# Streaming the pair weights through a 64-unit SBUF ring, and a deeper product ring with a later reduction

A Trainium2 kernel in raw Bass, reviewed for correctness before it was run.

## The reference

~~~python
import numpy as np
import jax
import jax.numpy as jnp
def _softmax(x, axis=-1):
    return jax.nn.softmax(x, axis=axis)
def _gelu(x):
    return jax.nn.gelu(x, approximate=True)
def _silu(x):
    return jax.nn.silu(x)
def _sigmoid(x):
    return jax.nn.sigmoid(x)
def _layernorm(x, axis=-1, eps=1e-05):
    m = jnp.mean(x, axis=axis, keepdims=True)
    v = jnp.var(x, axis=axis, keepdims=True)
    return (x - m) / jnp.sqrt(v + eps)
def _scatter_add(tgt, idx, src, axis=0):
    return tgt.at[idx].add(src)
def _segment_sum(src, seg, n):
    return jax.ops.segment_sum(src, seg, n)
kernel_name = 'mk_dlrm_tower_d1_rec_r8_a99a77'
def setup_inputs(seed: int=0):
    np.random.seed(seed)
    _w = jnp.asarray
    def _rec_inputs():
        import jax
        import jax.numpy as jnp
        _tk = jax.random.key(seed)
        dense_ctx = jax.random.normal(jax.random.fold_in(_tk, 190), (2048, 16), jnp.float32)
        ids = jnp.stack([jax.random.randint(jax.random.fold_in(_tk, 200 + f), (2048,), 0, v, jnp.int32) for f, v in enumerate([125000, 1000, 1000, 1000, 12500, 1250, 12500, 1250, 1250, 1000, 1000, 125000, 12500, 125000, 12500, 1000, 1000, 12500, 12500, 12500, 1250, 12500, 1000, 1000, 1250, 1000, 1000, 1000, 1250, 1250, 1250, 1000])], axis=1)
        tbl_0 = 0.05 * jax.random.normal(jax.random.fold_in(_tk, 500 + 0), (125000, 64), jnp.float32)
        tbl_1 = 0.05 * jax.random.normal(jax.random.fold_in(_tk, 500 + 1), (1000, 64), jnp.float32)
        tbl_2 = 0.05 * jax.random.normal(jax.random.fold_in(_tk, 500 + 2), (1000, 64), jnp.float32)
        tbl_3 = 0.05 * jax.random.normal(jax.random.fold_in(_tk, 500 + 3), (1000, 64), jnp.float32)
        tbl_4 = 0.05 * jax.random.normal(jax.random.fold_in(_tk, 500 + 4), (12500, 64), jnp.float32)
        tbl_5 = 0.05 * jax.random.normal(jax.random.fold_in(_tk, 500 + 5), (1250, 64), jnp.float32)
        tbl_6 = 0.05 * jax.random.normal(jax.random.fold_in(_tk, 500 + 6), (12500, 64), jnp.float32)
        tbl_7 = 0.05 * jax.random.normal(jax.random.fold_in(_tk, 500 + 7), (1250, 64), jnp.float32)
        tbl_8 = 0.05 * jax.random.normal(jax.random.fold_in(_tk, 500 + 8), (1250, 64), jnp.float32)
        tbl_9 = 0.05 * jax.random.normal(jax.random.fold_in(_tk, 500 + 9), (1000, 64), jnp.float32)
        tbl_10 = 0.05 * jax.random.normal(jax.random.fold_in(_tk, 500 + 10), (1000, 64), jnp.float32)
        tbl_11 = 0.05 * jax.random.normal(jax.random.fold_in(_tk, 500 + 11), (125000, 64), jnp.float32)
        tbl_12 = 0.05 * jax.random.normal(jax.random.fold_in(_tk, 500 + 12), (12500, 64), jnp.float32)
        tbl_13 = 0.05 * jax.random.normal(jax.random.fold_in(_tk, 500 + 13), (125000, 64), jnp.float32)
        tbl_14 = 0.05 * jax.random.normal(jax.random.fold_in(_tk, 500 + 14), (12500, 64), jnp.float32)
        tbl_15 = 0.05 * jax.random.normal(jax.random.fold_in(_tk, 500 + 15), (1000, 64), jnp.float32)
        tbl_16 = 0.05 * jax.random.normal(jax.random.fold_in(_tk, 500 + 16), (1000, 64), jnp.float32)
        tbl_17 = 0.05 * jax.random.normal(jax.random.fold_in(_tk, 500 + 17), (12500, 64), jnp.float32)
        tbl_18 = 0.05 * jax.random.normal(jax.random.fold_in(_tk, 500 + 18), (12500, 64), jnp.float32)
        tbl_19 = 0.05 * jax.random.normal(jax.random.fold_in(_tk, 500 + 19), (12500, 64), jnp.float32)
        tbl_20 = 0.05 * jax.random.normal(jax.random.fold_in(_tk, 500 + 20), (1250, 64), jnp.float32)
        tbl_21 = 0.05 * jax.random.normal(jax.random.fold_in(_tk, 500 + 21), (12500, 64), jnp.float32)
        tbl_22 = 0.05 * jax.random.normal(jax.random.fold_in(_tk, 500 + 22), (1000, 64), jnp.float32)
        tbl_23 = 0.05 * jax.random.normal(jax.random.fold_in(_tk, 500 + 23), (1000, 64), jnp.float32)
        tbl_24 = 0.05 * jax.random.normal(jax.random.fold_in(_tk, 500 + 24), (1250, 64), jnp.float32)
        tbl_25 = 0.05 * jax.random.normal(jax.random.fold_in(_tk, 500 + 25), (1000, 64), jnp.float32)
        tbl_26 = 0.05 * jax.random.normal(jax.random.fold_in(_tk, 500 + 26), (1000, 64), jnp.float32)
        tbl_27 = 0.05 * jax.random.normal(jax.random.fold_in(_tk, 500 + 27), (1000, 64), jnp.float32)
        tbl_28 = 0.05 * jax.random.normal(jax.random.fold_in(_tk, 500 + 28), (1250, 64), jnp.float32)
        tbl_29 = 0.05 * jax.random.normal(jax.random.fold_in(_tk, 500 + 29), (1250, 64), jnp.float32)
        tbl_30 = 0.05 * jax.random.normal(jax.random.fold_in(_tk, 500 + 30), (1250, 64), jnp.float32)
        tbl_31 = 0.05 * jax.random.normal(jax.random.fold_in(_tk, 500 + 31), (1000, 64), jnp.float32)
        _rk = jax.random.fold_in(_tk, 7)
        W_top1 = 0.0441942 * jax.random.normal(jax.random.fold_in(_tk, 801), (512, 512), jnp.float32)
        W_top2 = 0.0441942 * jax.random.normal(jax.random.fold_in(_tk, 802), (512, 256), jnp.float32)
        W_top3 = 0.0625 * jax.random.normal(jax.random.fold_in(_tk, 803), (256, 1), jnp.float32)
        b_top1 = jnp.zeros((512,), jnp.float32)
        b_top2 = jnp.zeros((256,), jnp.float32)
        return (dense_ctx, ids, tbl_0, tbl_1, tbl_2, tbl_3, tbl_4, tbl_5, tbl_6, tbl_7, tbl_8, tbl_9, tbl_10, tbl_11, tbl_12, tbl_13, tbl_14, tbl_15, tbl_16, tbl_17, tbl_18, tbl_19, tbl_20, tbl_21, tbl_22, tbl_23, tbl_24, tbl_25, tbl_26, tbl_27, tbl_28, tbl_29, tbl_30, tbl_31, W_top1, b_top1, W_top2, b_top2, W_top3)
    dense_ctx, ids, tbl_0, tbl_1, tbl_2, tbl_3, tbl_4, tbl_5, tbl_6, tbl_7, tbl_8, tbl_9, tbl_10, tbl_11, tbl_12, tbl_13, tbl_14, tbl_15, tbl_16, tbl_17, tbl_18, tbl_19, tbl_20, tbl_21, tbl_22, tbl_23, tbl_24, tbl_25, tbl_26, tbl_27, tbl_28, tbl_29, tbl_30, tbl_31, W_top1, b_top1, W_top2, b_top2, W_top3 = _rec_inputs()
    def _L0_rec_setup():
        import jax, jax.numpy as jnp
        import numpy as np
        FIELDS = 32
        EMBED = 64
        BATCH = 1024
        PAIR = FIELDS * (FIELDS - 1) // 2
        def _pair_ids(fields):
            pairs = np.array([(i, j) for i in range(fields - 1) for j in range(i + 1, fields)], dtype=np.int32)
            return (jnp.asarray(pairs[:, 0]), jnp.asarray(pairs[:, 1]))
        key = jax.random.key(seed)
        k1, k2 = jax.random.split(key)
        inputs = jax.random.normal(k1, (BATCH, FIELDS, EMBED), dtype=jnp.float32)
        w = 0.05 * jax.random.normal(k2, (PAIR, EMBED, EMBED), dtype=jnp.float32)
        return {'inputs': inputs, 'w': w}
    _L0_rec_all = _L0_rec_setup()
    _L0_rec_in = {k: v for k, v in _L0_rec_all.items() if k in ('w',)}
    del _L0_rec_all
    return {'dense_ctx': dense_ctx, 'ids': ids, 'tbl_0': tbl_0, 'tbl_1': tbl_1, 'tbl_2': tbl_2, 'tbl_3': tbl_3, 'tbl_4': tbl_4, 'tbl_5': tbl_5, 'tbl_6': tbl_6, 'tbl_7': tbl_7, 'tbl_8': tbl_8, 'tbl_9': tbl_9, 'tbl_10': tbl_10, 'tbl_11': tbl_11, 'tbl_12': tbl_12, 'tbl_13': tbl_13, 'tbl_14': tbl_14, 'tbl_15': tbl_15, 'tbl_16': tbl_16, 'tbl_17': tbl_17, 'tbl_18': tbl_18, 'tbl_19': tbl_19, 'tbl_20': tbl_20, 'tbl_21': tbl_21, 'tbl_22': tbl_22, 'tbl_23': tbl_23, 'tbl_24': tbl_24, 'tbl_25': tbl_25, 'tbl_26': tbl_26, 'tbl_27': tbl_27, 'tbl_28': tbl_28, 'tbl_29': tbl_29, 'tbl_30': tbl_30, 'tbl_31': tbl_31, 'W_top1': W_top1, 'b_top1': b_top1, 'W_top2': W_top2, 'b_top2': b_top2, 'W_top3': W_top3, 'L0_rec_w': _L0_rec_in['w']}
def reference(dense_ctx, ids, tbl_0, tbl_1, tbl_2, tbl_3, tbl_4, tbl_5, tbl_6, tbl_7, tbl_8, tbl_9, tbl_10, tbl_11, tbl_12, tbl_13, tbl_14, tbl_15, tbl_16, tbl_17, tbl_18, tbl_19, tbl_20, tbl_21, tbl_22, tbl_23, tbl_24, tbl_25, tbl_26, tbl_27, tbl_28, tbl_29, tbl_30, tbl_31, W_top1, b_top1, W_top2, b_top2, W_top3, L0_rec_w):
    import jax
    import jax.numpy as jnp
    def _L0_rec_ref(inputs, w):
        import jax, jax.numpy as jnp
        import numpy as np
        FIELDS = 32
        EMBED = 64
        BATCH = 1024
        PAIR = FIELDS * (FIELDS - 1) // 2
        def _pair_ids(fields):
            pairs = np.array([(i, j) for i in range(fields - 1) for j in range(i + 1, fields)], dtype=np.int32)
            return (jnp.asarray(pairs[:, 0]), jnp.asarray(pairs[:, 1]))
        ids_x, ids_y = _pair_ids(FIELDS)
        p = inputs[:, ids_x, :]
        q = inputs[:, ids_y, :]
        pw = jnp.einsum('bpi,pij->bpj', p, w)
        out = jnp.einsum('bpj,bpj->bp', pw, q)
        return out
    e = jnp.stack([tbl_0[ids[:, 0]], tbl_1[ids[:, 1]], tbl_2[ids[:, 2]], tbl_3[ids[:, 3]], tbl_4[ids[:, 4]], tbl_5[ids[:, 5]], tbl_6[ids[:, 6]], tbl_7[ids[:, 7]], tbl_8[ids[:, 8]], tbl_9[ids[:, 9]], tbl_10[ids[:, 10]], tbl_11[ids[:, 11]], tbl_12[ids[:, 12]], tbl_13[ids[:, 13]], tbl_14[ids[:, 14]], tbl_15[ids[:, 15]], tbl_16[ids[:, 16]], tbl_17[ids[:, 17]], tbl_18[ids[:, 18]], tbl_19[ids[:, 19]], tbl_20[ids[:, 20]], tbl_21[ids[:, 21]], tbl_22[ids[:, 22]], tbl_23[ids[:, 23]], tbl_24[ids[:, 24]], tbl_25[ids[:, 25]], tbl_26[ids[:, 26]], tbl_27[ids[:, 27]], tbl_28[ids[:, 28]], tbl_29[ids[:, 29]], tbl_30[ids[:, 30]], tbl_31[ids[:, 31]]], axis=1)
    z = _L0_rec_ref(e, L0_rec_w)
    z = z.reshape(z.shape[0], -1)
    h = jnp.concatenate([z, dense_ctx], axis=1)
    h = jnp.maximum(h @ W_top1 + b_top1, 0.0)
    h = jnp.maximum(h @ W_top2 + b_top2, 0.0)
    y = h @ W_top3
    return y
_drawn_inputs = setup_inputs
def setup_inputs(seed=0):
    import zlib
    import numpy as np
    out = dict(_drawn_inputs(seed))
    spreads = {'b_top1': (0.0, 0.1), 'b_top2': (0.0, 0.1)}
    factors = {'tbl_0': 6.305,
     'tbl_1': 5.962,
     'tbl_2': 5.844,
     'tbl_3': 5.538,
     'tbl_4': 4.872,
     'tbl_5': 6.279,
     'tbl_6': 5.496,
     'tbl_7': 4.922,
     'tbl_8': 5.735,
     'tbl_9': 5.592,
     'tbl_10': 5.69,
     'tbl_11': 5.374,
     'tbl_12': 5.344,
     'tbl_13': 5.157,
     'tbl_14': 5.902,
     'tbl_15': 5.59,
     'tbl_16': 5.172,
     'tbl_17': 5.959,
     'tbl_18': 5.068,
     'tbl_19': 5.357,
     'tbl_20': 5.117,
     'tbl_21': 5.738,
     'tbl_22': 5.961,
     'tbl_23': 5.823,
     'tbl_24': 5.973,
     'tbl_25': 5.197,
     'tbl_26': 5.745,
     'tbl_27': 5.66,
     'tbl_28': 5.843,
     'tbl_29': 5.661,
     'tbl_30': 5.509,
     'tbl_31': 6.114}
    for name, (base, spread) in spreads.items():
        noise = np.random.default_rng([zlib.crc32(name.encode()), seed]).standard_normal(out[name].shape)
        drawn = base * np.exp(spread * noise) if base else spread * noise
        out[name] = jnp.asarray(drawn.astype(out[name].dtype))
    for name, factor in factors.items():
        out[name] = (out[name] * factor).astype(out[name].dtype)
    return out
~~~

## The kernel before

This version passed the check below.

~~~python
from contextlib import ExitStack
import concourse.bass as bass
from concourse import mybir
BATCH, FIELDS, EMBED, CTX = 2048, 32, 64, 16
HID1, HID2 = 512, 256
P = 128
TILE = 512
TILES = BATCH // TILE
SUBS = TILE // P
DUOS, QUADS = FIELDS // 2, FIELDS // 4
HALF, BLOCK = EMBED // 2, 32
PAIRS = FIELDS * (FIELDS - 1) // 2
KTILES = 4
MLP_STEPS = HID1 // P + HID2 // P + 1
GATHERS = 16 * 2 * SUBS
def pair_index(i, j):
    return i * (FIELDS - 1) - i * (i - 1) // 2 + j - i - 1
def order_pieces():
    pieces = []
    for m in range(DUOS - 1, 1, -1):
        if m % 2 == 0:
            pieces.append(("duo", m, m + 1))
        pieces += [("low", m, q) for q in range(QUADS - 1, m // 2, -1)]
    pieces.insert(len(pieces) - 2, ("duo", 0, 1))
    return pieces + [("low", m, q) for q in range(QUADS - 1, 0, -1) for m in (1, 0)]
SECOND = {"duo": "twin", "low": "high"}
PIECES = order_pieces()
ROUND = 4
ROUNDS = 2 * len(PIECES) // ROUND
UNITS = []
for _r in range(ROUNDS):
    _two = PIECES[2 * _r:2 * _r + 2]
    UNITS += _two + [(SECOND[_k], _a, _b) for _k, _a, _b in _two]
NUNIT = len(UNITS)
def duos_of(u):
    kind, m, q = UNITS[u]
    return (m, q) if kind in ("duo", "twin") else (m, 2 * q, 2 * q + 1)
def moved_of(u):
    kind, m, q = UNITS[u]
    return (m, q) if kind in ("duo", "twin") else (m,)
FIRST_OF_DUO = [min(u for u in range(NUNIT) if m in duos_of(u)) for m in range(DUOS)]
FINAL_OF_DUO = [max(u for u in range(NUNIT) if m in moved_of(u)) for m in range(DUOS)]
FINAL_OF_QUAD = [max((u for u, (k, _, q) in enumerate(UNITS) if k == "high" and q == Q), default=-1) for Q in range(QUADS)]
ROUNDS_KT = ROUNDS // KTILES
W_PARTS = [(a, min(a + 16, NUNIT)) for a in (0, 1, 3, 6, 10, 15, 21)] + [(a, a + 20) for a in (28, 48, 68, 88, 108)]
W_PARTS = [(a, b) for (a, _), (b, _) in zip(W_PARTS, W_PARTS[1:] + [(NUNIT, 0)])]
MAIN = 3
P_SLOTS = 12
PAST = 2
LAG = 4
E_SLOTS = 6
Q_SLOTS = 8
G_SLOTS = 6
FULL = [r for r in range(ROUNDS) if all(PIECES[2 * r + h][0] == "low" for h in range(2))]
DMA_FOLDS = FULL
DVE_FOLDS = []
POOL_GATHERS = 4
def z_row(u, x, n):
    r, p = divmod(u, ROUND)
    kt, rr = divmod(r, ROUNDS_KT)
    return kt * P + 32 * (2 * (p % 2) + x) + 4 * rr + n + (2 if UNITS[u][0] == "twin" else 0)
def w1_rows():
    rows, ctx = [0] * (KTILES * P), 0
    for u, (kind, m, q) in enumerate(UNITS):
        for x in range(2):
            for n in range(4 if kind in ("low", "high") else 2):
                if kind == "twin" and n == x:
                    rows[z_row(u, x, n)] = PAIRS + ctx
                    ctx += 1
                elif kind == "twin":
                    k = q if x == 0 else m
                    rows[z_row(u, x, n)] = pair_index(2 * k, 2 * k + 1)
                else:
                    rows[z_row(u, x, n)] = pair_index(2 * m + x, 2 * q + n if kind == "duo" else 4 * q + n)
    return rows
W1_ROWS = w1_rows()
CTX_ROWS = [[(z % P, W1_ROWS[z] - PAIRS) for z in range(kt * P, kt * P + P) if W1_ROWS[z] >= PAIRS] for kt in range(KTILES)]
DUO_ROUNDS = (-8, -6, -4, -2, 0, 2, 4, 6, 8, 10, 12, 14, 16, 18, 20, 22)
MLP_ROUNDS = (3, 5, 7, 9, 11, 13, 15)
def order_events():
    due = {}
    for t in range(TILES):
        for j, r in enumerate(DUO_ROUNDS):
            m = DUOS - 1 - j
            at = t * NUNIT + ROUND * r if t else min(FIRST_OF_DUO[m] - (j > 6), ROUND * (r + 1) if j > 12 else NUNIT)
            due.setdefault(at, []).append(("duo", t, m))
        if t:
            for n, r in enumerate(MLP_ROUNDS):
                due.setdefault(t * NUNIT + ROUND * r, []).append(("mlp", t - 1, n))
    ev = []
    for t in range(TILES):
        for u in range(NUNIT):
            ev += due.get(t * NUNIT + u, [])
            ev.append(("unit", t, u))
            if u % ROUND == LAG - 1:
                r = t * ROUNDS + u // ROUND - PAST
                if r >= 0:
                    ev.append(("reduce", r // ROUNDS, r % ROUNDS))
                    if r % ROUNDS_KT == ROUNDS_KT - 1:
                        ev.append(("z", r // ROUNDS, r % ROUNDS // ROUNDS_KT))
    ev += [("reduce", TILES - 1, ROUNDS - k) for k in range(PAST, 0, -1)] + [("z", TILES - 1, KTILES - 1)]
    return ev + [("mlp", TILES - 1, n) for n in range(MLP_STEPS)]
EVENTS = order_events()
EVICTED = {}
for _e in EVENTS:
    if _e[0] in ("duo", "mlp"):
        EVICTED[_e] = len(EVICTED) + 1
def dlrm_tower(nc, const, ids, wsrc, w1, w2, w3, b1, b2, ctx_t, tables, out):
    F32, I32 = mybir.dt.float32, mybir.dt.int32
    ALU, ACT = mybir.AluOpType, mybir.ActivationFunctionType
    LOW, UP = slice(0, EMBED), slice(EMBED, P)
    with ExitStack() as stack:
        def sb(name, shape, dt=F32):
            return stack.enter_context(nc.sbuf_tensor(name, shape, dt))
        def sem(name):
            return stack.enter_context(nc.semaphore(name))
        const_sb = sb("const_sb", [P, const.shape[1]])
        ident = const_sb[:, 0:P]
        sel_duo = const_sb[:, P:P + 62]
        sel_quad = const_sb[:, P + 62:P + 122]
        idx = sb("idx", [P, TILES, FIELDS * SUBS], I32)
        emb = sb("emb", [P, G_SLOTS, SUBS, P])
        e_t = sb("e_t", [P, E_SLOTS, TILE])
        quad_t = sb("quad_t", [P, Q_SLOTS, 2, TILE])
        w_sb = sb("w_sb", [P, NUNIT, P])
        prod = sb("prod", [P, 2 * P_SLOTS, TILE])
        y_sb = sb("y_sb", [1, TILE])
        z_sb = sb("z_sb", [P, KTILES, TILE])
        h1 = sb("h1", [P, HID1 // P, TILE])
        h2 = sb("h2", [P, HID2 // P, TILE])
        w1_sb = sb("w1_sb", [P, KTILES, HID1])
        w2_sb = sb("w2_sb", [P, HID1 // P, HID2])
        w3_sb = sb("w3_sb", [P, HID2 // P])
        b1_sb = sb("b1_sb", [P, HID1 // P])
        b2_sb = sb("b2_sb", [P, HID2 // P])
        main_ps = stack.enter_context(nc.psum_tensor("main_ps", [P, 2 * MAIN, TILE], F32))
        z_ps = stack.enter_context(nc.psum_tensor("z_ps", [P, TILE], F32))
        x_ps = stack.enter_context(nc.psum_tensor("x_ps", [P, TILE], F32))
        const_in = sem("const_in")
        mlp_in = sem("mlp_in")
        ctx_in = sem("ctx_in")
        idx_in = [sem("idx_first"), sem("idx_rest")]
        w_in = [sem(f"w_in{k}") for k in range(len(W_PARTS))]
        gathered = [sem(f"gathered{s}") for s in range(G_SLOTS)]
        transposed = sem("transposed")
        evicted = sem("evicted")
        mains = sem("mains")
        products = sem("products")
        folded = sem("folded")
        dma_folded = [sem(f"dma_folded{k}") for k in range(3)]
        reduced = sem("reduced")
        z_out = sem("z_out")
        mlp_ps = sem("mlp_ps")
        y_out = sem("y_out")
        block = stack.enter_context(nc.Block())
        def duo_number(t, m):
            return DUOS * t + DUOS - 1 - m
        def e_duo(t, m, n=1):
            s = duo_number(t, m) % E_SLOTS
            return e_t[:, s:s + n, :]
        def quad_slot(t, q):
            return ((QUADS - 1) * t + QUADS - 1 - q) % Q_SLOTS
        def mlp_bank(t, n):
            return main_ps[:, n, :] if t == TILES - 1 and n < 2 * MAIN else x_ps[:, :]
        @block.gpsimd
        def _(pool):
            pool.wait_ge(idx_in[0], 16)
            pool.nop(nofuse=True)
            def gather(n, k):
                t, m = n // DUOS, DUOS - 1 - n % DUOS
                if n == DUOS and k == 0:
                    pool.wait_ge(idx_in[1], 16)
                    pool.nop(nofuse=True)
                if n >= G_SLOTS and k == 0:
                    pool.wait_ge(transposed, n - G_SLOTS + 1)
                    pool.nop(nofuse=True)
                odd, s = divmod(k, SUBS)
                f = 2 * m + odd
                pool.indirect_dma_start(
                    out=emb[:, n % G_SLOTS, s, odd * EMBED:(odd + 1) * EMBED], out_offset=None,
                    in_=tables[f], in_offset=bass.IndirectOffsetOnAxis(
                        ap=idx[:, t, f * SUBS + s:f * SUBS + s + 1], axis=0),
                ).then_inc(gathered[n % G_SLOTS], 16)
            def fold(t, r):
                n = len(DMA_FOLDS) * t + DMA_FOLDS.index(r)
                s = 2 * ((NUNIT * t + ROUND * r) % P_SLOTS)
                pool.wait_ge(products, NUNIT * t + ROUND * (r + 1))
                pool.nop(nofuse=True)
                pool.dma_start(prod[:, s:s + 4, :].rearrange("p a n -> p (a n)"), prod[:, s + 4:s + 8, :].rearrange("p a n -> p (a n)"),
                               accum_op=ALU.add).then_inc(dma_folded[n % 3], 16)
            todo = [(n, k) for n in range(TILES * DUOS) for k in range(2 * SUBS)]
            seen = G_SLOTS
            for kind, t, n in EVENTS:
                if kind == "duo":
                    seen = duo_number(t, n) + 1 + G_SLOTS
                elif kind == "unit" and n % ROUND == ROUND - 1:
                    room = len([g for g in todo if g[0] < seen])
                    for _ in range(min(room, POOL_GATHERS if t or n > 10 * ROUND else room)):
                        gather(*todo.pop(0))
                    if n // ROUND in DMA_FOLDS:
                        fold(t, n // ROUND)
            for s in range(G_SLOTS):
                pool.wait_ge(gathered[s], GATHERS * (TILES * DUOS // G_SLOTS))
        @block.sync
        def _(sp):
            sp.dma_start(idx[:, 0, :], ids[:, 0, :]).then_inc(idx_in[0], 16)
            sp.dma_start(const_sb[:, :], const).then_inc(const_in, 16)
            for k, (a, b) in enumerate(W_PARTS):
                sp.dma_start(w_sb[:, a:b, :], wsrc[:, a:b, :]).then_inc(w_in[k], 16)
                if k == 6:
                    sp.dma_start(idx[:, 1:, :], ids[:, 1:, :]).then_inc(idx_in[1], 16)
            for dst, src in ((w1_sb, w1), (w2_sb, w2)):
                sp.dma_start(dst[:, :, :], src).then_inc(mlp_in, 16)
            for dst, src in ((w3_sb, w3), (b1_sb, b1), (b2_sb, b2)):
                sp.dma_start(dst[:, :], src).then_inc(mlp_in, 16)
            for t in range(TILES):
                for kt in range(KTILES):
                    if CTX_ROWS[kt]:
                        sp.wait_ge(z_out, KTILES * t + kt + 1)
                    for row, f in CTX_ROWS[kt]:
                        sp.dma_start(z_sb[row:row + 1, kt, :], ctx_t[f:f + 1, t * TILE:(t + 1) * TILE]).then_inc(ctx_in, 16)
                if t > 0:
                    sp.wait_ge(evicted, EVICTED["mlp", t - 1, MLP_STEPS - 1])
                    sp.dma_start(out[:, (t - 1) * TILE:t * TILE], y_sb[:, :]).then_inc(y_out, 16)
            sp.wait_ge(evicted, EVICTED["mlp", TILES - 1, MLP_STEPS - 1])
            sp.dma_start(out[:, (TILES - 1) * TILE:], y_sb[:, :]).then_inc(y_out, 16)
            sp.wait_ge(y_out, 16 * TILES)
        @block.tensor
        def _(pe):
            def transpose_duo(t, m):
                n = duo_number(t, m)
                pe.wait_ge(gathered[n % G_SLOTS], GATHERS * (n // G_SLOTS + 1))
                before = EVICTED["duo", t, m] - 1
                if before:
                    pe.wait_ge(evicted, before)
                for s in range(SUBS):
                    last = nc.tensor.transpose(x_ps[:, s * P:(s + 1) * P], emb[:, n % G_SLOTS, s, :], ident)
                last.then_inc(transposed, 1)
            def main_products(t, u):
                kind, m, q = UNITS[u]
                for d in range(DUOS):
                    if FIRST_OF_DUO[d] == u:
                        pe.wait_ge(evicted, EVICTED["duo", t, d])
                for k, (a, _) in enumerate(W_PARTS):
                    if t == 0 and u == a:
                        pe.wait_ge(w_in[k], 16)
                done = NUNIT * t + u - MAIN + 1
                if done > 0:
                    pe.wait_ge(products, done)
                slot = 2 * ((NUNIT * t + u) % MAIN)
                even, odd = (e_duo(t, m + 1), e_duo(t, m)) if kind == "twin" else (e_duo(t, m), e_duo(t, m))
                nc.tensor.matmul(main_ps[:, slot, :], w_sb[LOW, u, :], even[LOW, 0, :], start=True, stop=True)
                nc.tensor.matmul(main_ps[:, slot + 1, :], w_sb[UP, u, :], odd[UP, 0, :], start=True, stop=True)\
                  .then_inc(mains, 1)
            def reduce_round(t, r):
                kt = r // ROUNDS_KT
                if r % ROUNDS_KT == 0 and KTILES * t + kt > 0:
                    pe.wait_ge(z_out, KTILES * t + kt)
                pe.wait_ge(products, NUNIT * t + ROUND * (r + 1))
                if r in DVE_FOLDS:
                    pe.wait_ge(folded, len(DVE_FOLDS) * t + DVE_FOLDS.index(r) + 1)
                if r in DMA_FOLDS:
                    n = len(DMA_FOLDS) * t + DMA_FOLDS.index(r)
                    pe.wait_ge(dma_folded[n % 3], 16 * (n // 3 + 1))
                rr = r % ROUNDS_KT
                for p in range(2 if r in DVE_FOLDS or r in DMA_FOLDS else ROUND):
                    kind, slot = UNITS[ROUND * r + p][0], 2 * ((NUNIT * t + ROUND * r + p) % P_SLOTS)
                    for x in range(2):
                        g = 2 * (p % 2) + x
                        if kind in ("low", "high"):
                            lhs = sel_quad[:, 28 - 4 * rr:60 - 4 * rr]
                        else:
                            s = 2 * rr + (kind == "twin")
                            lhs = sel_duo[:, 30 - 2 * s:62 - 2 * s]
                        last = nc.tensor.matmul(z_ps[32 * g:32 * g + 32, :], lhs, prod[:, slot + x, :], start=(rr == 0 and p < 2),
                                                stop=(rr == ROUNDS_KT - 1 and p >= 2 - 2 * (r in DVE_FOLDS or r in DMA_FOLDS)))
                last.then_inc(reduced, 1)
            def mlp(t, n):
                bank = mlp_bank(t, n)
                if t == 0 and n == 0:
                    pe.wait_ge(mlp_in, 5 * 16)
                if n == 0:
                    pe.wait_ge(ctx_in, 16 * CTX * (t + 1))
                pe.wait_ge(evicted, EVICTED["mlp", t, 0] - 1 if t == TILES - 1 and n else EVICTED["mlp", t, n] - 1)
                if t == TILES - 1:
                    pe.wait_ge(products, NUNIT * TILES)
                if n < HID1 // P:
                    w, x, m = w1_sb, z_sb, n
                elif n < MLP_STEPS - 1:
                    w, x, m = w2_sb, h1, n - HID1 // P
                else:
                    w, x, m = w3_sb, h2, 0
                depth = HID2 // P if x is h2 else KTILES
                for k in range(depth):
                    if n == 0 and k in (0, KTILES - 1):
                        pe.wait_ge(z_out, KTILES * (t + 1) - (k == 0))
                    if n == HID1 // P:
                        pe.wait_ge(evicted, EVICTED["mlp", t, k])
                    if x is h2:
                        pe.wait_ge(evicted, EVICTED["mlp", t, HID1 // P + k])
                        lhs, dst = w3_sb[:, k:k + 1], bank[0:1, :]
                    else:
                        lhs, dst = w[:, k, m * P:(m + 1) * P], bank[:, :]
                    last = nc.tensor.matmul(dst, lhs, x[:, k, :], start=(k == 0), stop=(k == depth - 1))
                last.then_inc(mlp_ps, 1)
            pe.wait_ge(const_in, 16)
            for kind, t, n in EVENTS:
                if kind == "duo":
                    transpose_duo(t, n)
                elif kind == "unit":
                    main_products(t, n)
                elif kind == "reduce":
                    reduce_round(t, n)
                elif kind == "mlp":
                    mlp(t, n)
        @block.vector
        def _(dve):
            for t in range(TILES):
                for u, (kind, m, q) in enumerate(UNITS):
                    n = NUNIT * t + u
                    dve.wait_ge(mains, n + 1)
                    if n >= P_SLOTS:
                        dve.wait_ge(reduced, (n - P_SLOTS) // ROUND + 1)
                    if kind == "twin":
                        e_q = e_duo(t, q, 2)
                    elif kind == "duo":
                        e_q = e_duo(t, q).to_broadcast([P, 2, TILE])
                    else:
                        h = int(kind == "high")
                        e_q = quad_t[:, quad_slot(t, q), h:h + 1, :].to_broadcast([P, 2, TILE])
                    slot, s = 2 * (n % MAIN), 2 * (n % P_SLOTS)
                    nc.vector.tensor_tensor(prod[:, s:s + 2, :], main_ps[:, slot:slot + 2, :], e_q, ALU.mult)\
                      .then_inc(products, 1)
                    if u % ROUND == 1 and n >= ROUND and (u // ROUND - 1) % ROUNDS in DVE_FOLDS:
                        dve.wait_ge(products, n - 1)
                        s = 2 * ((n - ROUND - 1) % P_SLOTS)
                        low, high = prod[:, s:s + ROUND, :], prod[:, s + ROUND:s + 2 * ROUND, :]
                        nc.vector.tensor_tensor(low, low, high, ALU.add).then_inc(folded, 1)
            if ROUNDS - 1 in DVE_FOLDS:
                dve.wait_ge(products, NUNIT * TILES)
                s = 2 * ((NUNIT * TILES - ROUND) % P_SLOTS)
                low, high = prod[:, s:s + ROUND, :], prod[:, s + ROUND:s + 2 * ROUND, :]
                nc.vector.tensor_tensor(low, low, high, ALU.add).then_inc(folded, 1)
        @block.scalar
        def _(act):
            def keep_duo(t, m):
                act.wait_ge(transposed, duo_number(t, m) + 1)
                past = duo_number(t, m) - E_SLOTS
                if past >= 0:
                    act.wait_ge(products, NUNIT * (past // DUOS) + FINAL_OF_DUO[DUOS - 1 - past % DUOS] + 1)
                q = m // 2
                if q > 0:
                    gone, r = divmod((QUADS - 1) * t + QUADS - 1 - q - Q_SLOTS, QUADS - 1)
                    if gone >= 0 and m % 2:
                        act.wait_ge(products, NUNIT * gone + FINAL_OF_QUAD[QUADS - 1 - r] + 1)
                    for h in range(2):
                        for x in range(2):
                            rows, to = EMBED * x + HALF * h, EMBED * (m % 2) + BLOCK * x
                            nc.scalar.activation(quad_t[to:to + BLOCK, quad_slot(t, q), h, :], x_ps[rows:rows + HALF, :], ACT.Copy)
                nc.scalar.activation(e_duo(t, m)[:, 0, :], x_ps[:, :], ACT.Copy).then_inc(evicted, 1)
            def z_tile(t, kt):
                act.wait_ge(reduced, ROUNDS * t + ROUNDS_KT * (kt + 1))
                if kt == 0 and t > 0:
                    act.wait_ge(mlp_ps, MLP_STEPS * (t - 1) + HID1 // P)
                nc.scalar.activation(z_sb[:, kt, :], z_ps[:, :], ACT.Copy).then_inc(z_out, 1)
            def mlp(t, n):
                if t == 0 and n == 0:
                    act.wait_ge(mlp_in, 5 * 16)
                act.wait_ge(mlp_ps, MLP_STEPS * t + n + 1)
                bank = mlp_bank(t, n)
                if n < HID1 // P:
                    ins = nc.scalar.activation(h1[:, n, :], bank[:, :], ACT.Relu, bias=b1_sb[:, n:n + 1])
                elif n < MLP_STEPS - 1:
                    m = n - HID1 // P
                    ins = nc.scalar.activation(h2[:, m, :], bank[:, :], ACT.Relu, bias=b2_sb[:, m:m + 1])
                else:
                    if t > 0:
                        act.wait_ge(y_out, 16 * t)
                    ins = nc.scalar.activation(y_sb[:, :], bank[0:1, :], ACT.Copy)
                ins.then_inc(evicted, 1)
            for kind, t, n in EVENTS:
                if kind == "duo":
                    keep_duo(t, n)
                elif kind == "z":
                    z_tile(t, n)
                elif kind == "mlp":
                    mlp(t, n)
def kernel(**inputs):
    import numpy as np
    import concourse.bacc as bacc
    from concourse.bass_utils import run_bass_kernel_spmd
    nc = bacc.Bacc("TRN2", target_bir_lowering=False, num_devices=1)
    a = {k: np.asarray(v) for k, v in inputs.items()}
    const = np.zeros((P, P + 122), np.float32)
    const[:, :P] = np.eye(P, dtype=np.float32)
    const[:EMBED, P + 30] = 1
    const[EMBED:, P + 31] = 1
    for n in range(4):
        const[BLOCK * n:BLOCK * n + BLOCK, P + 62 + 28 + n] = 1
    pair = a["L0_rec_w"]
    w = np.zeros((P, NUNIT, P), np.float32)
    for u, (kind, m, q) in enumerate(UNITS):
        for x in range(2):
            rows = slice(EMBED * x, EMBED * x + EMBED)
            if kind == "duo":
                for n in range(2):
                    w[rows, u, EMBED * n:EMBED * n + EMBED] = pair[pair_index(2 * m + x, 2 * q + n)]
            elif kind == "twin":
                if x == 0:
                    w[rows, u, EMBED:] = pair[pair_index(2 * q, 2 * q + 1)]
                else:
                    w[rows, u, :EMBED] = pair[pair_index(2 * m, 2 * m + 1)].T
            else:
                h = HALF * (kind == "high")
                for n in range(4):
                    w[rows, u, BLOCK * n:BLOCK * n + BLOCK] = pair[pair_index(2 * m + x, 4 * q + n)][:, h:h + HALF]
    arrays = {
        "const": const,
        "ids": a["ids"].reshape(TILES, SUBS, P, FIELDS).transpose(2, 0, 3, 1).reshape(P, TILES, FIELDS * SUBS),
        "w": w,
        "w1": a["W_top1"][W1_ROWS].reshape(KTILES, P, HID1).transpose(1, 0, 2),
        "w2": a["W_top2"].reshape(HID1 // P, P, HID2).transpose(1, 0, 2),
        "w3": a["W_top3"].reshape(HID2 // P, P).T,
        "b1": a["b_top1"].reshape(HID1 // P, P).T,
        "b2": a["b_top2"].reshape(HID2 // P, P).T,
        "ctx": a["dense_ctx"].T,
    }
    for f in range(FIELDS):
        arrays[f"tbl_{f}"] = a[f"tbl_{f}"]
    arrays = {f"in_{k}": np.ascontiguousarray(v) for k, v in arrays.items()}
    ap = {k: nc.dram_tensor(k, v.shape, mybir.dt.from_np(v.dtype), kind="ExternalInput").ap()
          for k, v in arrays.items()}
    out = nc.dram_tensor("out_y", (1, BATCH), mybir.dt.float32, kind="ExternalOutput").ap()
    dlrm_tower(nc, ap["in_const"], ap["in_ids"], ap["in_w"], ap["in_w1"], ap["in_w2"], ap["in_w3"], ap["in_b1"],
               ap["in_b2"], ap["in_ctx"], [ap[f"in_tbl_{f}"] for f in range(FIELDS)], out)
    r = run_bass_kernel_spmd(nc, [arrays], core_ids=[0])
    return r.results[0]["out_y"].reshape(BATCH, 1)
~~~

## The change

The pair weights no longer stay whole in SBUF. They pass through a ring of 64 units, loaded in parts of 8 and refilled by the sync queue once the main matmuls of the old part are done, which halves `w_sb`. The freed space goes to a product ring of 16 slots instead of 12, and each round is reduced three rounds after its units instead of two, so that the DMA folds have more time before TensorE needs them. The sync queue now walks `EVENTS`, so that weight refills, context rows and output stores are issued in program order.

~~~diff
--- before.py
+++ after.py
@@ -41,13 +41,13 @@
 FIRST_OF_DUO = [min(u for u in range(NUNIT) if m in duos_of(u)) for m in range(DUOS)]
 FINAL_OF_DUO = [max(u for u in range(NUNIT) if m in moved_of(u)) for m in range(DUOS)]
 FINAL_OF_QUAD = [max((u for u, (k, _, q) in enumerate(UNITS) if k == "high" and q == Q), default=-1) for Q in range(QUADS)]
 ROUNDS_KT = ROUNDS // KTILES
-W_PARTS = [(a, min(a + 16, NUNIT)) for a in (0, 1, 3, 6, 10, 15, 21)] + [(a, a + 20) for a in (28, 48, 68, 88, 108)]
-W_PARTS = [(a, b) for (a, _), (b, _) in zip(W_PARTS, W_PARTS[1:] + [(NUNIT, 0)])]
+W_SLOTS, W_PART = 64, 8
+W_PARTS = W_SLOTS // W_PART
 MAIN = 3
-P_SLOTS = 12
-PAST = 2
+P_SLOTS = 16
+PAST = 3
 LAG = 4
 E_SLOTS = 6
 Q_SLOTS = 8
 G_SLOTS = 6
@@ -121,9 +121,9 @@
         idx = sb("idx", [P, TILES, FIELDS * SUBS], I32)
         emb = sb("emb", [P, G_SLOTS, SUBS, P])
         e_t = sb("e_t", [P, E_SLOTS, TILE])
         quad_t = sb("quad_t", [P, Q_SLOTS, 2, TILE])
-        w_sb = sb("w_sb", [P, NUNIT, P])
+        w_sb = sb("w_sb", [P, W_SLOTS, P])
         prod = sb("prod", [P, 2 * P_SLOTS, TILE])
         y_sb = sb("y_sb", [1, TILE])
         z_sb = sb("z_sb", [P, KTILES, TILE])
         h1 = sb("h1", [P, HID1 // P, TILE])
@@ -139,9 +139,9 @@
         const_in = sem("const_in")
         mlp_in = sem("mlp_in")
         ctx_in = sem("ctx_in")
         idx_in = [sem("idx_first"), sem("idx_rest")]
-        w_in = [sem(f"w_in{k}") for k in range(len(W_PARTS))]
+        w_in = [sem(f"w_in{k}") for k in range(W_PARTS)]
         gathered = [sem(f"gathered{s}") for s in range(G_SLOTS)]
         transposed = sem("transposed")
         evicted = sem("evicted")
         mains = sem("mains")
@@ -204,27 +204,31 @@
         @block.sync
         def _(sp):
             sp.dma_start(idx[:, 0, :], ids[:, 0, :]).then_inc(idx_in[0], 16)
             sp.dma_start(const_sb[:, :], const).then_inc(const_in, 16)
-            for k, (a, b) in enumerate(W_PARTS):
-                sp.dma_start(w_sb[:, a:b, :], wsrc[:, a:b, :]).then_inc(w_in[k], 16)
-                if k == 6:
-                    sp.dma_start(idx[:, 1:, :], ids[:, 1:, :]).then_inc(idx_in[1], 16)
+            def load_weights(n):
+                if n >= W_PARTS:
+                    sp.wait_ge(mains, W_PART * (n - W_PARTS + 1))
+                a, s = W_PART * n % NUNIT, W_PART * (n % W_PARTS)
+                sp.dma_start(w_sb[:, s:s + W_PART, :], wsrc[:, a:a + W_PART, :]).then_inc(w_in[n % W_PARTS], 16)
+            for n in range(W_PARTS):
+                load_weights(n)
+            sp.dma_start(idx[:, 1:, :], ids[:, 1:, :]).then_inc(idx_in[1], 16)
             for dst, src in ((w1_sb, w1), (w2_sb, w2)):
                 sp.dma_start(dst[:, :, :], src).then_inc(mlp_in, 16)
             for dst, src in ((w3_sb, w3), (b1_sb, b1), (b2_sb, b2)):
                 sp.dma_start(dst[:, :], src).then_inc(mlp_in, 16)
-            for t in range(TILES):
-                for kt in range(KTILES):
-                    if CTX_ROWS[kt]:
-                        sp.wait_ge(z_out, KTILES * t + kt + 1)
-                    for row, f in CTX_ROWS[kt]:
-                        sp.dma_start(z_sb[row:row + 1, kt, :], ctx_t[f:f + 1, t * TILE:(t + 1) * TILE]).then_inc(ctx_in, 16)
-                if t > 0:
-                    sp.wait_ge(evicted, EVICTED["mlp", t - 1, MLP_STEPS - 1])
-                    sp.dma_start(out[:, (t - 1) * TILE:t * TILE], y_sb[:, :]).then_inc(y_out, 16)
-            sp.wait_ge(evicted, EVICTED["mlp", TILES - 1, MLP_STEPS - 1])
-            sp.dma_start(out[:, (TILES - 1) * TILE:], y_sb[:, :]).then_inc(y_out, 16)
+            for kind, t, n in EVENTS:
+                if kind == "unit" and n % W_PART == W_PART - 1 and NUNIT * t + n + W_SLOTS < NUNIT * TILES:
+                    load_weights((NUNIT * t + n) // W_PART + W_PARTS)
+                elif kind == "z":
+                    if CTX_ROWS[n]:
+                        sp.wait_ge(z_out, KTILES * t + n + 1)
+                    for row, f in CTX_ROWS[n]:
+                        sp.dma_start(z_sb[row:row + 1, n, :], ctx_t[f:f + 1, t * TILE:(t + 1) * TILE]).then_inc(ctx_in, 16)
+                elif kind == "mlp" and n == MLP_STEPS - 1:
+                    sp.wait_ge(evicted, EVICTED["mlp", t, n])
+                    sp.dma_start(out[:, t * TILE:(t + 1) * TILE], y_sb[:, :]).then_inc(y_out, 16)
             sp.wait_ge(y_out, 16 * TILES)
         @block.tensor
         def _(pe):
             def transpose_duo(t, m):
@@ -240,18 +244,18 @@
                 kind, m, q = UNITS[u]
                 for d in range(DUOS):
                     if FIRST_OF_DUO[d] == u:
                         pe.wait_ge(evicted, EVICTED["duo", t, d])
-                for k, (a, _) in enumerate(W_PARTS):
-                    if t == 0 and u == a:
-                        pe.wait_ge(w_in[k], 16)
+                if u % W_PART == 0:
+                    n = (NUNIT * t + u) // W_PART
+                    pe.wait_ge(w_in[n % W_PARTS], 16 * (n // W_PARTS + 1))
                 done = NUNIT * t + u - MAIN + 1
                 if done > 0:
                     pe.wait_ge(products, done)
                 slot = 2 * ((NUNIT * t + u) % MAIN)
                 even, odd = (e_duo(t, m + 1), e_duo(t, m)) if kind == "twin" else (e_duo(t, m), e_duo(t, m))
-                nc.tensor.matmul(main_ps[:, slot, :], w_sb[LOW, u, :], even[LOW, 0, :], start=True, stop=True)
-                nc.tensor.matmul(main_ps[:, slot + 1, :], w_sb[UP, u, :], odd[UP, 0, :], start=True, stop=True)\
+                nc.tensor.matmul(main_ps[:, slot, :], w_sb[LOW, u % W_SLOTS, :], even[LOW, 0, :], start=True, stop=True)
+                nc.tensor.matmul(main_ps[:, slot + 1, :], w_sb[UP, u % W_SLOTS, :], odd[UP, 0, :], start=True, stop=True)\
                   .then_inc(mains, 1)
             def reduce_round(t, r):
                 kt = r // ROUNDS_KT
                 if r % ROUNDS_KT == 0 and KTILES * t + kt > 0:
~~~

## The check

The check is the build for the chip, then a run in the instruction-level simulator with its race detector on. The run must end, and the outputs must be finite and agree with the reference within bounds. The ways it can end:

A. it passes
B. a data race: two accesses to the same memory (SBUF, PSUM or DRAM) that nothing orders, a PSUM bank conflict among them
C. a semaphore race: a wait that different increments can meet, or an increment or clear that is not ordered with a wait and can change what the wait sees
D. deadlock or hang: instructions wait on each other for ever, whether the build finds the cycle, the simulator stops, or the run times out
E. NaN or inf turns up in an output or on the way
F. wrong values: finite, but they differ from the reference by more than the check allows
G. a read of memory that was never written or still holds another tile's data, or an access out of bounds
H. the build refuses the kernel: no space, an operand or instruction that the hardware rules do not allow, or a check of the builder such as low-precision accumulation
I. the chip stops the program with an error

## The review, before the run

Sizes first. There are 64 pieces, so `NUNIT` = 128, `ROUNDS` = 32 and `ROUNDS_KT` = 8. SBUF per partition falls from about 209,900 to about 193,500 bytes, so it fits.

**Weight ring.** 128 is a multiple of 64, so `u % W_SLOTS` agrees with `s = W_PART * (n % W_PARTS)` in every tile. Parts 0..7 are preloaded. The event rule issues parts 8..63, the last at global unit 447. Part n waits `mains >= 8*(n-7)`, so every matmul that read the old part is done. TensorE waits `16 * (n // W_PARTS + 1)` on `w_in[n % 8]`. The next DMA on that semaphore needs `mains` values that TensorE produces only after this wait, so data and counts are ordered.

**Sync queue order.** Each wait concerns an event earlier than the refill it stands before. A refill is issued more than 50 units before its use. No cycle found. `ctx_in` still gets 16 DMAs per tile, all from kt 0..2. `y_out` counts are unchanged.

**PAST = 3.** `reduce(0,31)` and `z(0,3)` follow global unit 139, and `mlp(0,0)` is due at 140, so this just fits. `z(t,0)` follows unit 43 of its tile and `mlp(t-1,3)` is due at 36, so the `mlp_ps` wait can be met. The tail adds rounds 29, 30 and 31.

**Product ring slots.** A round starts at slot index 0, 8, 16 or 24, so a fold stays inside 32. DVE waits `reduced >= (n - 16)//4 + 1`. TensorE emits reduce r after unit 4(r+3)+3, before unit 4(r+4) needs it. There is no deadlock, and slot reuse is ordered provided the fold wait itself is sound.

**Fold semaphores.** This is the least trusted place. `dma_folded` still has three semaphores, indexed `n % 3`, and TensorE waits `16 * (n // 3 + 1)`. With 12 slots, three rounds were in flight: the products of round r+3 needed `reduced >= r+1`, so TensorE had already passed its wait for fold r. With 16 slots, four rounds are in flight.

The FULL rounds are 2, 4, 5, 7, 8, 9, 11, 12, 13, 14, 16–20, 22 and 24–31. Fold numbers 6 and 9 are rounds 11 and 14, and both use `dma_folded[0]`.

- Fold 14 waits only for `products >= 60`.
- Units 56..59 wait on DVE for `reduced >= (56-16)//4+1 = 11`, which covers rounds 0..10 and not round 11. The old value was 12.
- On TensorE, the matmuls of units 56..59 all come before `reduce_round(0, 11)`, which holds the wait `dma_folded[0] >= 48`.
- The Pool gathers between the folds wait on `transposed` from duo events before unit 59, so they add no edge.

So fold 14 may be issued and may increment `dma_folded[0]` while fold 11 is in flight and TensorE has not passed its wait. The wait for 48 can be met partly by fold 14's increments. The Trainium skill's DMA page says that two in-flight DMAs sharing a semaphore have this defect, since engines finish independently, and that one queue does not order completions.

The same happens for rounds (16,19), (17,20), (24,27), (25,28), (26,29), (27,30) and (28,31). Pairs four or more rounds apart, such as 5 and 9, remain ordered. A fourth semaphore would have matched the new depth.

In simulated time fold 11 has probably landed long before, since a round takes several microseconds. Values would then be right and only the race detector would object. A detector that treats Pool DMAs as FIFO would let it pass. A detector that drops the edge could instead name the `prod` bytes.

**Numerics and layouts.** Products, selectors and row order are unchanged.

Chances: A 0.13, B 0.07, C 0.74, D 0.02, E 0.005, F 0.01, G 0.01, H 0.01, I 0.005.

Forecast: C

## The result

The version failed with a semaphore race.

~~~text
SemaphoreRace: Pool (I-529) increments semaphore 124:dma_folded0 from 48 to 64 and is not ordered after PE (I-2571)'s wait for it >= 48, which can be met by Pool (I-478) (incremented it to 48) and also by this update: on hardware the wait may pass after either.
~~~

## The repair

A later version passed the same check. Against the failing version:

~~~diff
--- before.py
+++ after.py
@@ -147,7 +147,7 @@
         mains = sem("mains")
         products = sem("products")
         folded = sem("folded")
-        dma_folded = [sem(f"dma_folded{k}") for k in range(3)]
+        dma_folded = [sem(f"dma_folded{k}") for k in range(4)]
         reduced = sem("reduced")
         z_out = sem("z_out")
         mlp_ps = sem("mlp_ps")
@@ -187,7 +187,7 @@
                 pool.wait_ge(products, NUNIT * t + ROUND * (r + 1))
                 pool.nop(nofuse=True)
                 pool.dma_start(prod[:, s:s + 4, :].rearrange("p a n -> p (a n)"), prod[:, s + 4:s + 8, :].rearrange("p a n -> p (a n)"),
-                               accum_op=ALU.add).then_inc(dma_folded[n % 3], 16)
+                               accum_op=ALU.add).then_inc(dma_folded[n % 4], 16)
             todo = [(n, k) for n in range(TILES * DUOS) for k in range(2 * SUBS)]
             seen = G_SLOTS
             for kind, t, n in EVENTS:
@@ -265,7 +265,7 @@
                     pe.wait_ge(folded, len(DVE_FOLDS) * t + DVE_FOLDS.index(r) + 1)
                 if r in DMA_FOLDS:
                     n = len(DMA_FOLDS) * t + DMA_FOLDS.index(r)
-                    pe.wait_ge(dma_folded[n % 3], 16 * (n // 3 + 1))
+                    pe.wait_ge(dma_folded[n % 4], 16 * (n // 4 + 1))
                 rr = r % ROUNDS_KT
                 for p in range(2 if r in DVE_FOLDS or r in DMA_FOLDS else ROUND):
                     kind, slot = UNITS[ROUND * r + p][0], 2 * ((NUNIT * t + ROUND * r + p) % P_SLOTS)
~~~

## Which parts matter

Each of these was run through the same check:

- only the part of the repair at lines 150 to 150 (from `dma_folded = [sem(f"dma_folded{k}") for k in range(3)]`) of the failing version: failed with a semaphore race, as before
- only the part of the repair at lines 190 to 190 (from `accum_op=ALU.add).then_inc(dma_folded[n % 3], 16)`) of the failing version: was refused by the build ("IndexError: list index out of range /   line 438, in kernel: dlrm_tower(nc, ap["in_const"], ap["in_ids"], ap["in_w"], ap["in_w1"], ap["in_w2"], ap["in_w3"], ap["in_b1"], /   line 165, in dlrm_tower: @block.gpsimd")
- only the part of the repair at lines 268 to 268 (from `pe.wait_ge(dma_folded[n % 3], 16 * (n // 3 + 1))`) of the failing version: was refused by the build ("IndexError: list index out of range /   line 438, in kernel: dlrm_tower(nc, ap["in_const"], ap["in_ids"], ap["in_w"], ap["in_w1"], ap["in_w2"], ap["in_w3"], ap["in_b1"], /   line 232, in dlrm_tower: @block.tensor")
- the repair without its part at lines 150 to 150 (from `dma_folded = [sem(f"dma_folded{k}") for k in range(3)]`) of the failing version: was refused by the build ("IndexError: list index out of range /   line 438, in kernel: dlrm_tower(nc, ap["in_const"], ap["in_ids"], ap["in_w"], ap["in_w1"], ap["in_w2"], ap["in_w3"], ap["in_b1"], /   line 165, in dlrm_tower: @block.gpsimd")
- the repair without its part at lines 190 to 190 (from `accum_op=ALU.add).then_inc(dma_folded[n % 3], 16)`) of the failing version: deadlocked ("DeadlockException: Deadlock detected! / simulate(): machine quiescent with 41 timeline(s) still parked — deadlock: /   core 0 I-2031: parked on SemWait { wait: SyncWait { sync_type: semaphore, id: 129, ant_name: Some("z_out"), wait_mode: sem_ge_imm, wait_value: Some(1), wait_reg: None }, receive_overhead_ns: 0 }")
- the repair without its part at lines 268 to 268 (from `pe.wait_ge(dma_folded[n % 3], 16 * (n // 3 + 1))`) of the failing version: deadlocked ("DeadlockException: Deadlock detected! / simulate(): machine quiescent with 22 timeline(s) still parked — deadlock: /   core 0 I-2048: parked on SemWait { wait: SyncWait { sync_type: semaphore, id: 129, ant_name: Some("z_out"), wait_mode: sem_ge_imm, wait_value: Some(2), wait_reg: None }, receive_overhead_ns: 0 }")

## Why

**The fault.** The change set `P_SLOTS = 16` and `PAST = 3` but left the fold semaphores at three. Pool increments `dma_folded[n % 3]`, and TensorE waits `pe.wait_ge(dma_folded[n % 3], 16 * (n // 3 + 1))`. The semaphore serves fold n+3 as well as fold n. The reuse relies on Pool not issuing fold n+3 before TensorE has passed its wait for fold n.

**Counting to the message.** The folded rounds begin 2, 4, 5, 7, 8, 9, 11, 12, 13, 14. Folds 0, 3, 6 and 9 use `dma_folded[0]`; they are rounds 2, 7, 11 and 14, and bring it to 16, 32, 48 and 64. The message therefore concerns fold 6 (round 11, to 48), TensorE's wait for 48 in `reduce_round(0, 11)`, and fold 9 (round 14, 48 to 64). This is the first pair on one semaphore that is only three rounds apart. Earlier pairs are four or five apart.

Fold 9 waits for `products >= 60`. Two paths could have placed that after TensorE's wait, and the change removed both.

- DVE waits `reduced >= (n - P_SLOTS) // ROUND + 1`. For units 56..59 this was 12 with 12 slots, which includes round 11. With 16 slots it is 11, which does not.
- TensorE emits the reduction of round 11 after unit 55 when `PAST` is 2, so the matmuls of round 14 came after the wait. With `PAST = 3` it comes after unit 59, so those matmuls come before it.

Nothing is left that orders fold 9 after that wait, and its increments can meet the wait meant for fold 6.

**The repair.** It makes four semaphores and changes both index expressions from 3 to 4. Folds n and n+4 lie at least four rounds apart. The products of round r+4 wait for `reduced >= r+1`, which TensorE raises only after its wait for round r's fold. The order is real, so this is a cure.

**The parts.** All three lines are needed together.

- The list alone still fails with a semaphore race, because both indices stay at `n % 3`.
- Either index line alone, or both without the longer list, gives the `IndexError`.
- Without the Pool line, TensorE's `reduce_round(0, 7)` stands after unit 43 and waits on `dma_folded[3]`, which nobody increments. `reduced` stops at 7 and `z_out` never reaches 1, which agrees with the parked wait for 1.
- Without the TensorE line, Pool's fourth increment of `dma_folded[0]` is fold 12, round 18. TensorE's wait for 64 is in `reduce_round(0, 14)`, issued after unit 71 and before the matmuls of units 72..75. Fold 12 needs the products of those units. Each waits for the other, `reduced` stops at 14, and `z_out` stays below 2, which agrees with that run.

The weight ring and the rewritten sync queue are untouched by the repair and have nothing to do with the fault.

**Not settled.** The run names one pair. That later pairs such as rounds 16 and 19 are exposed follows from the counting only. Whether values would differ in the simulator is not shown. Going back to `PAST = 2` with 16 slots should restore the order through `mains`; not run.

## On a chip

It could do harm on a chip: the Trainium skill's DMA page says each engine posts its own increment, and that two in-flight DMAs on one semaphore let a wait pass before the earlier one has fully landed, which was observed on trn2. By the code, TensorE would then reduce partly folded `prod` data, and DVE might overwrite slots the fold is still reading. How often this would happen with folds three rounds apart is not shown.

## The review in hindsight

The review was right, down to the pair that the tool reported. The deciding step was putting numbers into the semaphore reuse: "Units 56..59 wait on DVE for `reduced >= (56-16)//4+1 = 11`, which covers rounds 0..10 and not round 11." It then closed the other possible paths, through TensorE's program order and through Pool's waits on `transposed`, before it called the two unordered.

One gap is real but small. It explains the old ordering by the slot count alone: "With 12 slots, three rounds were in flight". In the old code `PAST = 2` also placed the reduction of round 11 before the matmuls of units 56..59, which orders fold 9 through `mains` and `products` whatever the ring depth. The fault needs both edges gone, and the review does not say that the later reduction removed the second one.

## What to carry to other kernels

When a change deepens a ring or delays its consumer, list every semaphore array indexed modulo a constant and recompute how many operations can be in flight before the consumer's wait. Check the smallest distance between two uses of one semaphore, and look for an edge from the earlier wait to the later increment. The DMA page asks for one semaphore per in-flight slot, since a later DMA's increments can fill an earlier DMA's count. Change the array length, the producer's index and the waiter's index together: here every partial repair raced, failed to build or deadlocked.
